# A change to a kernel

A Trainium2 kernel in raw Bass for eight cores. Each change is traced through the code before it is run; then its result is given, and at the end why.

## The inputs

From the reference program:

~~~python
kernel_name = 'mk_decoder_preln_d1_seqx_r4_27d2e2'
~~~

The reference program's inputs, by name, type and shape, before any split over the cores:

~~~text
x: float32 [16, 256, 256]
ctx_1024: float32 [16, 256, 256]
mask_1x1xSxS2_ik0: int32 [1, 1, 256, 256]
L0_attn_Wq: float32 [256, 256]
L0_attn_Wk: float32 [256, 256]
L0_attn_Wv: float32 [256, 256]
L0_xattn_wq: float32 [256, 256]
L0_xattn_wk: float32 [256, 256]
L0_xattn_wv: float32 [256, 256]
L0_xattn_wo: float32 [256, 256]
L0_ffn_w1: float32 [8, 256, 128]
L0_ffn_b1: float32 [8, 128]
L0_ffn_w2: float32 [8, 128, 256]
L0_ffn_b2: float32 [8, 256]
L0_ffn_centroids: float32 [8, 256]
L0_ffn_w_route: float32 [8, 256]
~~~

## The kernel

This version passes the check below. Parts that the changes do not touch are left out, as marked.

~~~python
from contextlib import ExitStack
import concourse.bass as bass
from concourse import mybir
ALU = mybir.AluOpType
ACT = mybir.ActivationFunctionType
AX_X = mybir.AxisListType.X
F32 = mybir.dt.float32
F32R = mybir.dt.float32r
BF16 = mybir.dt.bfloat16
I32 = mybir.dt.int32
NCORES = 8
BATCHES = 16
NB = BATCHES // NCORES
P = 128
S = 256
T = S // P
D = 256
C = D // P
H = 16
DK = D // H
HC = P // DK
E = 8
DE = 128
EPS = 1e-5
MASKED = -float(2 ** 32)
LOWEST = -3.0e38
INV_SQRT_D = 1.0 / 16.0
INV_SQRT_DK = 0.25
NORM_MAX = 1e12
QROWS = 3 * DK
MROWS = QROWS + 1
HALF = 64
VW = 2 * DK
GROUP = 4
NGROUPS = NB * H // GROUP
NPROBS = 8
GROWS = 96
HEADS = NB * H
LAG = 8
PV_LAG = 2
STEPS = HEADS + LAG + PV_LAG
WARM = {"warm0": 10, "warm4": 1, "warm1": 3, "warm2": 3}
RAMP_WARM = [0, 2, 2, 2, 2, 2, 2, 2, 1, 2, 1, 1]
BEFORE = [("warm0", 0), ("wqk", 0), ("xT", 0), ("selfY", 0), ("selfS", 0), ("xT", 1), ("selfV", 0), ("selfPT", 0),
          ("alive", 0), ("warm4", 0), ("selfO", 0), ("keys", 0), ("keys", 1), ("selfY", 1), ("x2T", 0), ("maskT", 0),
          ("queries", 0), ("selfS", 1), ("selfV", 1), ("warm1", 0), ("selfPT", 1), ("warm2", 0)]
DURING = {0: [("selfO", 1)], 2: [("values", 0)], 3: [("values", 1)], 5: [("x2T", 1)], 8: [("queries", 1)],
          27: [("natural0", 0), ("natural1", 0)], 28: [("attT", 0)], 31: [("wo", 0)], 36: [("x3T", 0)],
          37: [("logits", 0)], 39: [("logitsT", 0)]}
MAX_STEP = {GROUP * g + GROUP: g for g in range(NGROUPS)}
PV_STEP = {GROUP * g + GROUP - 1 + LAG + PV_LAG: g for g in range(NGROUPS)}
AHEAD = {40: 1, 41: 1}
AFTER = [("hidden0", 0), ("hidden1", 0), ("natural0", 1), ("natural1", 1), ("hidden2", 0), ("gatesT", 0),
# ... lines 54 to 57 left out
HALVED = {(f"hidden{name[4]}", b) for name, b in AFTER if name.startswith("rest")}
SUMS = [(e, part) for pair in range(E // 2) for part in range(2) for e in (2 * pair, 2 * pair + 1)]
SUMMED = {"sum0": SUMS[:9], "sum1": SUMS[9:12], "sum2": SUMS[12:]}
FREED = ("gate2", 1)
NBANKS = 7
CROSS_BANKS = (4, 5, 6)
def place_work():
    bank, turn, uses = {}, {}, [0] * NBANKS
    def put(item, k):
        bank[item] = k
        uses[k] += 1
        turn[item] = uses[k]
    for i, item in enumerate(item for item in BEFORE if item[0] not in WARM):
        put(item, i % NBANKS)
    before = list(uses)
# ... lines 73 to 81 left out
    for name, b in AFTER:
# ... lines 83 to 87 left out
        if name == "sum0":
            held = [bank["out0", b], bank["out1", b]]
    return bank, turn, before
BANK, TURN, USES_BEFORE = place_work()
BY_POOL = ("xT", "selfY")
SPLIT = ("xT", "selfY", "selfV", "selfPT", "x2T", "attT", "x3T")
WV_SELF, WQ, WK, WV, WO = range(5)
PAIRS = [i ^ HC for i in range(32)]
def wait(engine, semaphore, value):
    if value > 0:
        engine.wait_ge(semaphore, value)
def decoder_layer(nc, x, ctxT_in, mask, Wq, Wk, weights, w1, b1, w2, b2, cent, routes,
                  c_ident, c_onehot, c_cos, c_sin, out):
    with ExitStack() as stack:
        def sb(name, shape, dt=F32):
            return stack.enter_context(nc.sbuf_tensor(name, shape, dt))
        def parts(name, shape):
            return sb(name + "_hi", shape, F32R), sb(name + "_lo", shape, F32R)
        def bank(name):
            return stack.enter_context(nc.psum_tensor(name, [P, 2, 256], F32))
        def sem(name):
            return stack.enter_context(nc.semaphore(name))
        scores_ps = [bank("scores0_ps"), bank("scores1_ps")]
        scoresT_ps = [bank("scoresT0_ps"), bank("scoresT1_ps")]
        pv_ps = bank("pv_ps")
        work_ps = scores_ps + scoresT_ps + [bank(f"work{k}_ps") for k in range(len(CROSS_BANKS))]
        ident = sb("ident", [P, P])
        ident_b = sb("ident_b", [P, P], BF16)
        cos_k = sb("cos_k", [P, S])
        sin_k = sb("sin_k", [P, S])
        cos_q = sb("cos_q", [P, S])
        sin_q = sb("sin_q", [P, S])
        onehot = sb("onehot", [GROWS, E, P], F32R)
        wqk = parts("wqk", [P, C, D])
        wT = parts("wT", [P, 5, C, D])
        w1s = parts("w1s", [P, C, E, DE])
        w2s = parts("w2s", [P, E, D])
        raw_experts = sb("raw_experts", [P, 4 * D])
        raw_routes = sb("raw_routes", [P, C, 2 * E])
        minus = sb("minus", [H, S], F32R)
        b1T = sb("b1T", [P, E])
        b2s = sb("b2s", [GROWS, D], F32R)
        b2raw = sb("b2raw", [GROWS, D])
        cwT = parts("cwT", [P, C, 2 * E])
        cent_s = sb("cent_s", [E, D])
        cent_sq = sb("cent_sq", [E, D])
# ... lines 134 to 155 left out
        cosn = sb("cosn", [P, NB, 4, T])
        first = [parts(f"first{b}", [P, C, S]) for b in range(NB)]
        second = [parts(f"second{b}", [P, C, S]) for b in range(NB)]
        third = [parts(f"third{b}", [P, C, S]) for b in range(NB)]
        xT = x2T = first
        selfY = selfPT = attT = second
        selfV = x3T = third
        parts_of = {"xT": xT, "selfY": selfY, "selfV": selfV, "selfPT": selfPT, "x2T": x2T, "attT": attT, "x3T": x3T}
        whole = {name: sb(f"{name}_whole", [P, C, S]) for name in BY_POOL}
        self_max = sb("self_max", [P, NB, T])
        self_bias = sb("self_bias", [P, NB, T])
        self_sum = sb("self_sum", [P, NB, T])
        self_rec = sb("self_rec", [P, NB, T])
        ctxT = parts("ctxT", [P, C, NB * S])
        rope = [sb(f"rope{j}", [P, 2, 2 * S], F32R) for j in range(2)]
        kstack = sb("kstack", [P, H, S], F32R)
        qstack = sb("qstack", [P, H, S], F32R)
        vals = [sb(f"vals{b}", [P, T, H, VW]) for b in range(NB)]
        maxima = sb("maxima", [P, NB, T, H])
        mrow = sb("mrow", [GROUP, 2, S], F32R)
        probs = sb("probs", [P, NPROBS, T, S])
        att = sb("att", [P, GROUP, S])
        att_rec = sb("att_rec", [P, NB, T, H])
        logits_s = sb("logits_s", [P, NB, S])
        logits2 = sb("logits2", [P, NB, T, 2 * E])
        logit = sb("logit", [P, NB, T, E])
        top = sb("top", [P, NB, T, 8])
        shifted = sb("shifted", [P, NB, T, E])
        expd = sb("expd", [P, NB, T, E])
        kept = sb("kept", [P, NB, T, E])
        ksum = sb("ksum", [P, NB, T])
        krec = sb("krec", [P, NB, T])
        gates = sb("gates", [P, NB, T, GROWS])
        gatesT = [sb(f"gatesT{b}", [GROWS, S], F32R) for b in range(NB)]
        gated = [[t[:, 8 * k:8 * k + 8, :] for k in range(2)] for t in (kstack[:], qstack[:])]
        hidden = [probs[:, 4 * b:4 * b + 4].rearrange("p a t s -> p (a t) s") for b in range(NB)]
        raw_qk = [probs[:, 0], probs[:, 1]]
        raw_mask = probs[:, 2].bitcast(I32)
        raw_weight = [probs[:, 3 + i] for i in range(5)]
        raw_ctx = vals[0][:].rearrange("p t h w -> p (t h w)").rearrange("p (c n) -> p c n", c=C)
        raw_onehot = att[0:GROWS].rearrange("p a b -> p (a b)").rearrange("p (e j) -> p e j", e=E)
        const_names = ("ident", "cos", "sin", "onehot", "mask", "minus", "b1", "cent", "routes")
        loaded = {name: sem(f"{name}_loaded") for name in const_names}
        raw_loaded = [sem("raw_Wq_loaded"), sem("raw_Wk_loaded")]
        weight_loaded = [sem(f"weight{i}_loaded") for i in range(5)]
        experts_loaded = [sem(f"experts{i}_loaded") for i in range(4)]
        b2_loaded = sem("b2_loaded")
        x_loaded = [sem(f"x{b}_loaded") for b in range(NB)]
        ctx_loaded = [sem(f"ctx{c}_loaded") for c in range(C)]
        small_set = sem("small_set")
        b2_zeroed = sem("b2_zeroed")
        vals_set = sem("vals_set")
        minus_set = sem("minus_set")
        ident_rounded = sem("ident_rounded")
        mask_made = sem("mask_made")
        alive_spread = sem("alive_spread")
        mask_ready = sem("mask_ready")
        cent_square = sem("cent_square")
        cent_newton = sem("cent_newton")
        weights_rounded = sem("weights_rounded")
        weights_split = [sem(f"weight{i}_split") for i in range(5)]
        ctx_rounded = sem("ctx_rounded")
        ctx_split = sem("ctx_split")
# ... lines 219 to 253 left out
        scores_ready = sem("scores_ready")
# ... lines 255 to 269 left out
        gated_rounded = sem("gated_rounded")
        gated_split = [[sem(f"gated{b}{i}_split") for i in range(4)] for b in range(NB)]
        stored = sem("stored")
        def W(name, b):
            return work_ps[BANK[name, b]]
        def begin(pe, name, b):
            wait(pe, work_copied[BANK[name, b]], TURN[name, b] - 1)
        def ready(engine, name, b):
            engine.wait_ge(work_ready[BANK[name, b]], TURN[name, b])
        def copied(engine, name, b):
            engine.wait_ge(work_copied[BANK[name, b]], TURN[name, b])
        def split(engine, name, b):
            if b == 1 and name in BY_POOL:
                engine.wait_ge(pool_split[name], 1)
            else:
                copied(engine, name, b)
        def taken(ins, name, b):
            ins.then_inc(work_copied[BANK[name, b]], 1)
        def stack_rows(b, n):
            return slice(HALF * b, HALF * b + n)
        def experts_parts(i):
            return [(t[:, i] if i < 2 else u[:, 4 * (i - 2):4 * (i - 1)]).rearrange("p a b -> p (a b)")
                    for t, u in zip(w1s, w2s)]
        def keys_raw(c):
            return rope[c][:, 1].bitcast(F32), rope[c][:, 0].bitcast(F32)
        def queries_parts(b):
            if b == 0:
                places = [probs[:, k].rearrange("p t s -> p (t s)") for k in range(2)]
                return [place.bitcast(F32R) for place in places], (places[1], places[0])
            places = [rope[0][:, k] for k in range(2)]
            return places, (places[1].bitcast(F32), places[0].bitcast(F32))
        block = stack.enter_context(nc.Block())
        @block.sync
        def _(sp):
            outv = out.rearrange("b (t p) d -> p b t d", p=P)
            xv = x.rearrange("b (t p) d -> p b t d", p=P)
            def load_weight(i):
                sp.dma_start(raw_weight[i], weights[i]).then_inc(weight_loaded[i], 16)
            sp.dma_start(xr[:, 0], xv[:, 0]).then_inc(x_loaded[0], 16)
            sp.dma_start(raw_qk[0], Wq.rearrange("(c p) d -> p c d", p=P)).then_inc(raw_loaded[0], 16)
            sp.dma_start(ident[:], c_ident).then_inc(loaded["ident"], 16)
            load_weight(WV_SELF)
            sp.dma_start(xr[:, 1], xv[:, 1]).then_inc(x_loaded[1], 16)
            load_weight(WK)
            for c in range(C):
                sp.dma_start(raw_ctx[:, c], ctxT_in[c]).then_inc(ctx_loaded[c], 16)
            sp.dma_start(raw_mask, mask.rearrange("a b (t p) k -> p (a b t) k", p=P)).then_inc(loaded["mask"], 16)
            sp.dma_start(cos_k[:], c_cos).then_inc(loaded["cos"], 16)
            sp.dma_start(sin_k[:], c_sin).then_inc(loaded["sin"], 16)
            load_weight(WQ)
            load_weight(WV)
            sp.dma_start(cent_s[:], cent).then_inc(loaded["cent"], 16)
            sp.wait_ge(minus_set, 1)
            for b in range(NB):
                row = HALF * b + QROWS
                sp.dma_start(kstack[row:row + 1].bitcast(F32), minus[:].bitcast(F32)).then_inc(loaded["minus"], 16)
            sp.dma_start(raw_routes[:], routes).then_inc(loaded["routes"], 16)
            sp.dma_start(b1T[:], b1).then_inc(loaded["b1"], 16)
            load_weight(WO)
            sp.wait_ge(b2_zeroed, 1)
            for r in range(3):
                sp.dma_start(b2raw[32 * r:32 * r + E], b2).then_inc(b2_loaded, 16)
            def load_experts(i):
                wait(sp, experts_split, i)
                dst = raw_experts[:].rearrange("p (e j) -> p e j", e=E if i < 2 else E // 2)
                src = w1[:, i] if i < 2 else w2[:, 4 * (i - 2):4 * (i - 1)]
                sp.dma_start(dst, src).then_inc(experts_loaded[i], 16)
            load_experts(0)
            sp.dma_start(raw_onehot, c_onehot.rearrange("r (e p) -> r e p", e=E)).then_inc(loaded["onehot"], 16)
            def stack_part(j, b, c, r, src, semaphore):
                rows_ = slice(HALF * b + DK * r, HALF * b + DK * r + DK)
                sp.dma_start((kstack, qstack)[j][rows_, HC * c:HC * c + HC].bitcast(F32), src.bitcast(F32)).then_inc(
                    semaphore, 16)
            def stack_keys(b, c):
                for part, places, made in ((0, (0, 2), k_rounded), (1, (1,), k_split)):
                    sp.wait_ge(made[b], c + 1)
                    for r in places:
                        stack_part(0, b, c, r, rope[c][:, part, b * S:(b + 1) * S], k_stacked[C * b + c])
            def stack_queries(b, c):
                for part, places, made in ((0, (0, 1), q_rounded), (1, (2,), q_split)):
                    sp.wait_ge(made, C * b + c + 1)
                    for r in places:
                        stack_part(1, b, c, r, queries_parts(b)[0][part][:, c * S:(c + 1) * S], q_stacked[C * b + c])
            def send_maxima(g):
                b, h = divmod(GROUP * g, H)
                copied(sp, "max", g)
                sp.dma_start(qstack[HALF * b + QROWS:HALF * b + MROWS, h:h + GROUP].bitcast(F32),
                             mrow[:, g % 2].bitcast(F32)).then_inc(mrow_loaded[g % 2], 16)
            for c in range(C):
                stack_keys(0, c)
                stack_queries(0, c)
            for g in range(NGROUPS):
                send_maxima(g)
                if g == 0:
                    for c in range(C):
                        stack_keys(1, c)
# ... lines 366 to 369 left out
            for b in range(NB):
                for t in range(T):
                    copied(sp, f"out{t}", b)
                    sp.dma_start(outv[:, b, t], xr[:, b, t]).then_inc(stored, 16)
            sp.wait_ge(stored, 16 * NB * T)
        @block.gpsimd
        def _(pool):
            g = nc.gpsimd
            for t, value in ((half_c, 0.5), (three_c, 3.0), (sixteenth_c, 1.0 / 16.0), (power_c, -0.5),
                             (logit_scale, 1.0)):
                g.memset(t[:], value).then_inc(small_set, 1)
            pool.wait_ge(small_set, 5)
            g.memset(b2raw[:], 0.0).then_inc(b2_zeroed, 1)
            g.memset(minus[:].bitcast(F32), -1.0).then_inc(minus_set, 1)
            def root(l, b):
                n = NB * l + b
                pool.wait_ge(ln_var, n + 1)
                g.tensor_tensor(rs0[:, n, 0:2], var[:, n, 0:2], power_c[:, 0:2], ALU.pow).then_inc(ln_power, 1)
            def inverse_norm(b):
                n = 2 * NB + b
                plain, exact, value = rs0[:, n, 2:4], rstd[:, n, 2:4], var[:, n, 2:4]
                done = [8 * b]
                def then(ins):
                    done[0] += 1
                    ins.then_inc(cosn_ready, 1)
                    pool.wait_ge(cosn_ready, done[0])
# ... lines 396 to 404 left out
                g.tensor_tensor(cosn[:, b, 2], cosn[:, b, 1], sixteenth_c[:], ALU.mult).then_inc(cosn_ready, 1)
            def low_part(dst, src, hi):
                return g.tensor_tensor(dst, src, hi.bitcast(F32), ALU.subtract)
            def split_weight(i, nth):
                pool.wait_ge(weights_rounded, nth)
                low_part(wT[1][:, i], raw_weight[i], wT[0][:, i]).then_inc(weights_split[i], 1)
            def split_context(c):
                pool.wait_ge(ctx_rounded, c + 1)
                low_part(ctxT[1][:, c], raw_ctx[:, c], ctxT[0][:, c]).then_inc(ctx_split, 1)
            def mix_keys(b, c):
                pool.wait_ge(k_paired[b], c + 1)
                pool.wait_ge(loaded["sin"], 16)
                pairs = keys_raw(c)[1][:, b * S:(b + 1) * S]
                g.tensor_tensor(pairs, pairs, sin_k[:], ALU.mult).then_inc(k_mixed[b], 1)
            def sum_keys(b, c):
                turned, pairs = (t[:, b * S:(b + 1) * S] for t in keys_raw(c))
                pool.wait_ge(k_mixed[b], c + 1)
                if b == 0:
                    pool.wait_ge(k_turned, c + 1)
                else:
                    copied(pool, "keys", c)
                g.tensor_tensor(turned, turned, pairs, ALU.add).then_inc(k_summed[b], 1)
            def split_keys(b, c):
                k = slice(b * S, (b + 1) * S)
                pool.wait_ge(k_rounded[b], c + 1)
                low_part(rope[c][:, 1, k], keys_raw(c)[0][:, k], rope[c][:, 0, k]).then_inc(k_split[b], 1)
            def split_out(name, b):
                copied(pool, name, b)
                hi, lo = parts_of[name][b]
                low_part(lo[:], whole[name][:], hi[:]).then_inc(pool_split[name], 1)
            def turn_queries(b):
                (hi, lo), (turned, pairs) = queries_parts(b)
                copied(pool, "alive", 0)
                for c in range(C):
                    k = slice(c * S, (c + 1) * S)
                    pool.wait_ge(q_paired, c + 1)
                    g.tensor_tensor(pairs[:, k], pairs[:, k], sin_q[:], ALU.mult).then_inc(q_mixed, 1)
                    pool.wait_ge(q_mixed, C + c + 1)
                    if c == C - 1:
                        copied(pool, "queries", b)
                    else:
                        pool.wait_ge(q_turned_first, 1)
                    g.tensor_tensor(turned[:, k], turned[:, k], pairs[:, k], ALU.add).then_inc(q_summed, 1)
                    pool.wait_ge(q_rounded, C * b + c + 1)
                    low_part(lo[:, k], turned[:, k], hi[:, k]).then_inc(q_split, 1)
            def split_experts(i):
                pool.wait_ge(experts_rounded, i + 1)
                hi, lo = experts_parts(i)
                low_part(lo, raw_experts[:], hi).then_inc(experts_split, 1)
            def low_gated(b, i):
                pool.wait_ge(gated_rounded, 4 * b + i + 1)
                k = slice(2 * i, 2 * i + 2)
                low_part(gated[b][1][:, k], hidden[b][:, k], gated[b][0][:, k]).then_inc(gated_split[b][i], 1)
            def centroid_norms():
                v = cent_n[:, 1:2]
                pool.wait_ge(cent_square, 2)
                g.tensor_tensor(cent_n[:, 2:3], v, power_c[0:E, 0:1], ALU.pow).then_inc(cent_newton, 1)
                pool.wait_ge(cent_newton, 1)
                g.tensor_tensor(cent_n[:, 3:4], cent_n[:, 2:3], cent_n[:, 2:3], ALU.mult).then_inc(cent_newton, 1)
                pool.wait_ge(cent_newton, 2)
                g.tensor_tensor(cent_n[:, 4:5], cent_n[:, 3:4], v, ALU.mult).then_inc(cent_newton, 1)
                pool.wait_ge(cent_newton, 3)
                g.tensor_scalar(cent_n[:, 5:6], cent_n[:, 4:5], -0.5, 1.5, ALU.mult, ALU.add).then_inc(cent_newton, 1)
                pool.wait_ge(cent_newton, 4)
                g.tensor_tensor(logit_scale[0:E], cent_n[:, 5:6], cent_n[:, 2:3], ALU.mult).then_inc(cent_newton, 1)
            root(0, 0)
            split_weight(WV_SELF, 1)
            root(0, 1)
            split_weight(WK, 2)
            split_context(0)
            split_context(1)
            split_weight(WQ, 3)
            pool.wait_ge(ctx_split, C)
            for b in range(NB):
                g.memset(vals[b][:, :, :, DK:VW], 1.0).then_inc(vals_set, 1)
            split_out("xT", 1)
            root(1, 0)
            mix_keys(0, 0)
            sum_keys(0, 0)
            mix_keys(0, 1)
            split_keys(0, 0)
            split_out("selfY", 1)
            sum_keys(0, 1)
            split_weight(WV, 4)
            split_keys(0, 1)
            mix_keys(1, 0)
            sum_keys(1, 0)
            mix_keys(1, 1)
            split_keys(1, 0)
            sum_keys(1, 1)
            root(1, 1)
            split_keys(1, 1)
            split_weight(WO, 5)
            split_experts(0)
            turn_queries(1)
            pool.wait_ge(b2_rounded, 1)
            pool.wait_ge(q_split, NB * C)
            low_part(b2s[64:GROWS], b2raw[64:GROWS], b2s[64:GROWS]).then_inc(b2_split, 1)
            pool.wait_ge(b2_split, 1)
            g.memset(gates[:], 0.0).then_inc(vals_set, 1)
            g.memset(logits_s[:], 0.0).then_inc(vals_set, 1)
            centroid_norms()
            pool.wait_ge(routes_rounded, 1)
# ... lines 508 to 519 left out
        def _(act):
# ... lines 521 to 523 left out
            def round_weight(i):
                act.wait_ge(weight_loaded[i], 16)
                a.copy(wT[0][:, i], raw_weight[i]).then_inc(weights_rounded, 1)
            def round_context(c):
                act.wait_ge(ctx_loaded[c], 16)
                a.copy(ctxT[0][:, c], raw_ctx[:, c]).then_inc(ctx_rounded, 1)
            def round_experts(i):
                act.wait_ge(experts_loaded[i], 16)
                a.copy(experts_parts(i)[0], raw_experts[:]).then_inc(experts_rounded, 1)
            def round_out(name, b):
                ready(act, name, b)
                hi, lo = parts_of[name][b]
                a.copy(hi[:], W(name, b)[:]).then_inc(rounded[name], 1)
                if b == 1 and name in BY_POOL:
                    taken(a.copy(whole[name][:], W(name, b)[:]), name, b)
            def round_keys(b, c):
                k = slice(b * S, (b + 1) * S)
                act.wait_ge(k_summed[b], c + 1)
                a.copy(rope[c][:, 0, k], keys_raw(c)[0][:, k]).then_inc(k_rounded[b], 1)
            def centre(l, b):
                n = NB * l + b
                act.wait_ge(ln_var, n + 1)
                for t in range(T):
                    last = a.activation(rows[b][:, t], xr[:, b, t], ACT.Identity, bias=neg_mean[:, n, t:t + 1])
                last.then_inc(ln_centred, 1)
            def scale_rows(l, b):
                n = NB * l + b
                act.wait_ge(ln_centred, l + 1)
                act.wait_ge(ln_newton, 4 * n + 4)
                for t in range(T):
                    last = a.activation(rows[b][:, t], rows[b][:, t], ACT.Copy, scale=rstd[:, n, t:t + 1])
                last.then_inc(xn_ready[b], 1)
            def round_queries(b, c):
                act.wait_ge(q_summed, C * b + c + 1)
                k = slice(c * S, (c + 1) * S)
                (hi, lo), (turned, pairs) = queries_parts(b)
                a.copy(hi[:, k], turned[:, k]).then_inc(q_rounded, 1)
            def copy_values(b):
                ready(act, "values", b)
                act.wait_ge(vals_set, b + 1)
                taken(a.copy(vals[b][:, :, :, 0:DK], W("values", b)[:].rearrange("p t (h d) -> p t h d", h=H)),
                      "values", b)
            def spread_alive():
                act.wait_ge(mask_made, 2)
                act.wait_ge(loaded["ident"], 16)
                for t in range(T):
                    a.activation(alive_b[:, t], ident[:], ACT.Identity, bias=alive[:, t:t + 1], scale=0.0).then_inc(
                        alive_spread, 1)
            def make_mask():
                act.wait_ge(mask_made, 3)
                for t in range(T):
                    a.activation(maskN[:, t], maskN[:, t], ACT.Identity, bias=alive_shift[:, t:t + 1],
                                 scale=alive_scale[:, t:t + 1]).then_inc(mask_ready, 1)
            def copy_mask():
                ready(act, "maskT", 0)
                taken(a.copy(maskT[:], W("maskT", 0)[:]), "maskT", 0)
            def self_softmax(b):
                act.wait_ge(self_bias_ready, b + 1)
                for t in range(T):
                    last = a.activation(rows[b][:, t], W("selfS", b)[:, t], ACT.Exp, bias=self_bias[:, b, t:t + 1],
                                        scale=INV_SQRT_D, accum_out=self_sum[:, b, t:t + 1])
                taken(last, "selfS", b)
            def softmax(i):
                act.wait_ge(scoresT_ready, i + 1)
                if i == 0:
                    for w in weights_split:
                        act.wait_ge(w, 1)
                wait(act, pv_done, (i - NPROBS) // GROUP + 1)
                a.activation(probs[:, i % NPROBS], scoresT_ps[i % 2][:], ACT.Exp, scale=INV_SQRT_DK).then_inc(
                    probs_ready, 1)
            def round_maxima(g):
                ready(act, "max", g)
                wait(act, mrow_loaded[g % 2], 16 * (g // 2))
                taken(a.copy(mrow[:, g % 2], W("max", g)[0:GROUP, 0, :]), "max", g)
            def copy_attention(k):
                act.wait_ge(pv_done, 2 * k + 2)
                half = k % 2
                if half == 0 and k:
                    copied(act, "natural1", 0)
                a.copy(att[:, 2 * half:2 * half + 2, :], pv_ps[:]).then_inc(att_copied, 1)
            def scaled_logits(b):
                ready(act, "logits", b)
                act.wait_ge(vals_set, 4)
                act.wait_ge(cent_newton, 5)
                taken(a.activation(logits_s[0:2 * E, b], W("logits", b)[0:2 * E, 0, :], ACT.Copy,
                                   scale=logit_scale[:]), "logits", b)
            def gate_exponentials(b):
                act.wait_ge(gate_shift, b + 1)
                a.activation(expd[:, b], shifted[:, b], ACT.Exp).then_inc(gate_exp, 1)
            def gates_out(b):
                ready(act, "gatesT", b)
                a.copy(gatesT[b][:], W("gatesT", b)[0:GROWS, 0, :]).then_inc(gatesT_rounded, 1)
            def expert_rows(b, i):
                name = f"hidden{i}"
                ready(act, name, b)
                for k in range(2):
                    e = 2 * i + k
                    last = a.activation(hidden[b][:, e], W(name, b)[:, k], ACT.Gelu, bias=b1T[:, e:e + 1])
                taken(last, name, b)
            def round_gated(b, i):
                copied(act, f"gate{i}", b)
                a.copy(gated[b][0][:, 2 * i:2 * i + 2], hidden[b][:, 2 * i:2 * i + 2]).then_inc(gated_rounded, 1)
            round_weight(WV_SELF)
            act.wait_ge(work_ready[BANK["wqk", 0]], TURN["wqk", 0])
# ... lines 628 to 658 left out
            def round_constants():
                act.wait_ge(b2_loaded, 48)
                a.copy(b2s[:], b2raw[:]).then_inc(b2_rounded, 1)
                act.wait_ge(loaded["b1"], 16)
                act.wait_ge(loaded["onehot"], 16)
                a.copy(onehot[:], raw_onehot).then_inc(onehot_rounded, 1)
# ... lines 665 to 708 left out
        def _(dve):
            v = nc.vector
            def carry(i):
                v.memset(carrier[:, i:i + 1], 0.0)
# ... lines 713 to 755 left out
            def split_out(name, b):
                dve.wait_ge(rounded[name], b + 1)
                hi, lo = parts_of[name][b]
                taken(v.tensor_tensor(lo[:], W(name, b)[:], hi[:].bitcast(F32), ALU.subtract), name, b)
            def mask_bits():
                dve.wait_ge(loaded["mask"], 16)
                v.tensor_scalar(maskN[:], raw_mask, 0.0, None, ALU.not_equal).then_inc(mask_made, 1)
            def find_alive():
                dve.wait_ge(mask_made, 1)
                v.tensor_reduce(alive[:], maskN[:], AX_X, ALU.max).then_inc(mask_made, 1)
            def scale_alive():
                dve.wait_ge(mask_made, 2)
                v.tensor_scalar(alive_scale[:], alive[:], -MASKED, None, ALU.mult)
                v.tensor_scalar(alive_shift[:], alive[:], MASKED, None, ALU.mult).then_inc(mask_made, 1)
            def turned_masks():
                ready(dve, "alive", 0)
                dve.wait_ge(loaded["cos"], 16)
                dve.wait_ge(loaded["sin"], 16)
                v.tensor_tensor(cos_q[:], cos_k[:], W("alive", 0)[:, 0, :], ALU.mult)
                taken(v.tensor_tensor(sin_q[:], sin_k[:], W("alive", 0)[:, 0, :], ALU.mult), "alive", 0)
            def self_maximum(b):
                ready(dve, "selfS", b)
                v.tensor_reduce(self_max[:, b], W("selfS", b)[:], AX_X, ALU.max).then_inc(self_max_found, 1)
                dve.wait_ge(self_max_found, b + 1)
                v.tensor_scalar(self_bias[:, b], self_max[:, b], -INV_SQRT_D, None, ALU.mult).then_inc(
                    self_bias_ready, 1)
            def add_self_attention(b):
                copied(dve, "selfS", b)
                v.reciprocal(self_rec[:, b], self_sum[:, b]).then_inc(self_rec_ready, 1)
                dve.wait_ge(self_rec_ready, b + 1)
                ready(dve, "selfO", b)
                for t in range(T):
                    last = v.scalar_tensor_tensor(xr[:, b, t], W("selfO", b)[:, t], self_rec[:, b, t:t + 1],
                                                  xr[:, b, t], ALU.mult, ALU.add)
                taken(last, "selfO", b)
            def turn_keys(b, c):
                k = slice(b * S, (b + 1) * S)
                turned, pairs = (t[:, k] for t in keys_raw(c))
                ready(dve, "keys", c)
                dve.wait_ge(loaded["cos"], 16)
                v.stream_shuffle(pairs, W("keys", c)[:, b], PAIRS).then_inc(k_paired[b], 1)
                ins = v.tensor_tensor(turned, W("keys", c)[:, b], cos_k[:], ALU.mult)
                if b == 0:
                    ins.then_inc(k_turned, 1)
                else:
                    taken(ins, "keys", c)
            def turn_queries(b, c):
                ready(dve, "queries", b)
                copied(dve, "alive", 0)
                turned, pairs = (t[:, c * S:(c + 1) * S] for t in queries_parts(b)[1])
                ps = W("queries", b)[:, c]
                v.stream_shuffle(pairs, ps, PAIRS).then_inc(q_turned, 1)
                ins = v.tensor_tensor(turned, ps, cos_q[:], ALU.mult)
                if c == C - 1:
                    taken(ins, "queries", b)
                dve.wait_ge(q_turned, c + 1)
                v.tensor_tensor(pairs, pairs, sin_q[:], ALU.mult).then_inc(q_mixed, 1)
                dve.wait_ge(q_mixed, c + 1)
                v.tensor_tensor(turned, turned, pairs, ALU.add).then_inc(q_summed, 1)
            def split_queries(b, c):
                dve.wait_ge(q_rounded, C * b + c + 1)
                k = slice(c * S, (c + 1) * S)
                (hi, lo), (turned, pairs) = queries_parts(b)
                v.tensor_tensor(lo[:, k], turned[:, k], hi[:, k].bitcast(F32), ALU.subtract).then_inc(q_split, 1)
# ... lines 820 to 833 left out
            def head_max(i):
                b, h = divmod(i, H)
                dve.wait_ge(scores_ready, i + 1)
                if i == 0:
                    dve.wait_ge(mask_ready, T)
                carry(2 + i % 2)
                for t in range(T):
                    ps = scores_ps[i % 2][:, t]
                    last = v.tensor_tensor_reduce(ps, ps, maskN[:, t], 1.0, LOWEST, ALU.add, ALU.max,
                                                  maxima[:, b, t, h:h + 1])
                last.then_inc(max_found, 1)
            def normalise_attention(b, t):
                name = f"natural{t}"
                ready(dve, name, b)
                heads = W(name, b)[:].rearrange("p a (g w) -> p (a g) w", w=VW)
                v.reciprocal(att_rec[:, b, t], heads[:, :, DK]).then_inc(att_rec_ready, 1)
                dve.wait_ge(att_rec_ready, T * b + t + 1)
                taken(v.tensor_tensor(rows[b][:, t].rearrange("p (h d) -> p h d", h=H), heads[:, :, 0:DK],
                                      att_rec[:, b, t].unsqueeze(2).to_broadcast([P, H, DK]), ALU.mult), name, b)
            def add_attention(b):
                ready(dve, "wo", b)
                taken(v.tensor_tensor(xr[:, b], xr[:, b], W("wo", b)[:], ALU.add), "wo", b)
# ... lines 856 to 890 left out
            def gates_low_part(b):
                dve.wait_ge(gatesT_rounded, b + 1)
                taken(v.tensor_tensor(gatesT[b][32:32 + E], W("gatesT", b)[32:32 + E, 0, :],
                                      gatesT[b][32:32 + E].bitcast(F32), ALU.subtract), "gatesT", b)
            def apply_gate(b, i):
                name = f"gate{i}"
                copied(dve, f"hidden{i}", b)
                ready(dve, name, b)
                k = slice(2 * i, 2 * i + 2)
                taken(v.tensor_tensor(hidden[b][:, k], hidden[b][:, k], W(name, b)[:], ALU.mult), name, b)
            def round_experts(i):
                dve.wait_ge(experts_loaded[i], 16)
                v.tensor_copy(experts_parts(i)[0], raw_experts[:]).then_inc(experts_rounded, 1)
            def low_gated(b, i):
                dve.wait_ge(gated_rounded, 4 * b + i + 1)
                k = slice(2 * i, 2 * i + 2)
                v.tensor_tensor(gated[b][1][:, k], hidden[b][:, k], gated[b][0][:, k].bitcast(F32),
                                ALU.subtract).then_inc(gated_split[b][i], 1)
            def add_experts(b, t):
                name = f"out{t}"
                ready(dve, name, b)
                taken(v.tensor_tensor(xr[:, b, t], xr[:, b, t], W(name, b)[:, 0], ALU.add), name, b)
# ... lines 913 to 944 left out
            def centroid_squares():
                dve.wait_ge(loaded["cent"], 16)
                carry(5)
                v.tensor_tensor_reduce(cent_sq[:], cent_s[:], cent_s[:], 1.0, 0.0, ALU.mult, ALU.add,
                                       cent_n[:, 0:1]).then_inc(cent_square, 1)
                dve.wait_ge(cent_square, 1)
                v.tensor_scalar(cent_n[:, 1:2], cent_n[:, 0:1], 1e-24, None, ALU.max).then_inc(cent_square, 1)
# ... lines 952 to 991 left out
        def _(pe):
            t_ = nc.tensor
            def transposed(dst, src):
                for c in range(C):
                    for t in range(T):
                        last = t_.transpose(dst[:, c, t * P:(t + 1) * P], src[:, t, c * P:(c + 1) * P], ident[:])
                return last
            def accumulate(dst, factors):
                terms = []
                for left, right in factors:
                    terms += [(left[0], right[0]), (left[0], right[1]), (left[1], right[0])]
                for i, (left, right) in enumerate(terms):
                    last = t_.matmul(dst, left, right, start=i == 0, stop=i == len(terms) - 1)
                return last
            def product(dst, left, right, late=1, low_ready=None, other_ready=None):
                other, low = ((0, 1), (1, 0)) if late == 0 else ((1, 0), (0, 1))
                for ready_, (l, r) in ((None, (0, 0)), (other_ready, other), (low_ready, low)):
                    if ready_:
                        ready_()
                    for m in range(2):
                        for c in range(C):
                            last = t_.matmul(dst[:, m], left[l][:, c, m * P:(m + 1) * P], right[r][:, c, :],
                                             start=(l, r, m, c) == (0, 0, 0, 0),
                                             stop=(l, r) == low and m == 1 and c == C - 1)
                return last
            def weight(i):
                pe.wait_ge(weights_split[i], 1)
                return [t[:, i] for t in wT]
            def of_batch(b):
                return [t[:, :, b * S:(b + 1) * S] for t in ctxT]
            def make_wqk(ps):
                for w in raw_loaded:
                    pe.wait_ge(w, 16)
                for m in range(2):
                    for c in range(C):
                        last = t_.matmul(ps[:, m], raw_qk[0][:, c, m * P:(m + 1) * P], raw_qk[1][:, c, :],
                                         start=c == 0, stop=c == C - 1)
                return last
            def keep_warm(n):
                for _ in range(n):
                    t_.matmul(pv_ps[:].rearrange("p a b -> p (a b)"), nc.const_aps.tensor(1.0, [P, P], BF16),
                              nc.const_aps.tensor(1.0, [P, 2 * S], BF16), start=True, stop=True)
            def work(name, b, halves=(0, 1)):
# ... lines 1035 to 1077 left out
                elif name == "max":
                    pe.wait_ge(max_found, GROUP * b + GROUP)
                    batch, h = divmod(GROUP * b, H)
                    for t in range(T):
# ... lines 1082 to 1095 left out
                elif name == "logits":
                    pe.wait_ge(rounded["x3T"], b + 1)
                    pe.wait_ge(routes_split, 1)
                    for w, x_ in ((0, 0), (1, 0), (0, 1)):
                        if x_:
                            copied(pe, "x3T", b)
                        for c in range(C):
                            last = t_.matmul(ps[0:2 * E, 0, :], cwT[w][:, c, :], x3T[b][x_][:, c, :],
                                             start=(w, x_, c) == (0, 0, 0), stop=x_ == 1 and c == C - 1)
                elif name == "logitsT":
                    copied(pe, "logits", b)
                    for t in range(T):
                        last = t_.transpose(ps[:, 0, t * P:(t + 1) * P], logits_s[:, b, t * P:(t + 1) * P], ident[:])
                elif name == "gatesT":
                    pe.wait_ge(gates_ready, b + 1)
                    for t in range(T):
                        last = t_.transpose(ps[0:GROWS, 0, t * P:(t + 1) * P], gates[:, b, t, :], ident[:])
                elif name.startswith("hidden"):
                    i = int(name[6])
# ... lines 1115 to 1119 left out
                elif name.startswith("gate"):
# ... lines 1121 to 1123 left out
                    for k in range(2):
                        last = t_.matmul(ps[:, k], onehot[:, 2 * i + k, :], gatesT[b][:], start=True, stop=True)
                if halves[-1] == 1:
                    last.then_inc(work_ready[BANK[name, b]], 1)
            def sum_experts(b, products):
                if products[0] == SUMS[0]:
# ... lines 1130 to 1134 left out
                    for t in range(T):
                        t_.matmul(W(f"out{t}", b)[:, 0], gatesT[b][:, t * P:(t + 1) * P], b2s[:], start=True, stop=False)
                pieces = [(e, part, t) for e, part in products for t in range(T)]
                if b == NB - 1 and products[-1] == SUMS[-1]:
                    pieces.sort(key=lambda piece: piece[2])
                for e, part, t in pieces:
                    if e % 2 == 0 and t == 0:
                        if part == 0:
                            pe.wait_ge(gated_rounded, 4 * b + e // 2 + 1)
                        else:
                            pe.wait_ge(gated_split[b][e // 2], 1)
                    for w in w2s[:2 - part]:
                        last = t_.matmul(W(f"out{t}", b)[:, 0], gated[b][part][:, e, t * P:(t + 1) * P], w[:, e, :],
                                         start=False, stop=(e, part) == SUMS[-1])
                    if (e, part) == SUMS[-1]:
                        last.then_inc(work_ready[BANK[f"out{t}", b]], 1)
            def scores(i):
                b, h = divmod(i, H)
                if h % HC == 0:
                    pe.wait_ge(k_stacked[C * b + h // HC], 48)
                    pe.wait_ge(q_stacked[C * b + h // HC], 48)
                if i < 2:
                    wait(pe, work_copied[i], USES_BEFORE[i])
                wait(pe, max_found, i - 1)
                for t in range(T):
                    rows_ = stack_rows(b, QROWS)
                    last = t_.matmul(scores_ps[i % 2][:, t], qstack[rows_, h, t * P:(t + 1) * P], kstack[rows_, h, :],
                                     start=True, stop=True)
                last.then_inc(scores_ready, 1)
            def scoresT(i):
                b, h = divmod(i, H)
                g = i // GROUP
                if i % GROUP == 0:
                    pe.wait_ge(mrow_loaded[g % 2], 16 * (g // 2 + 1))
                if i == 0:
                    pe.wait_ge(loaded["minus"], 16 * NB)
                    copied(pe, "maskT", 0)
                    pe.wait_ge(ident_rounded, 1)
                if i < 2:
                    wait(pe, work_copied[2 + i], USES_BEFORE[2 + i])
                wait(pe, probs_ready, i - 1)
                for t in range(T):
                    rows_ = stack_rows(b, MROWS)
                    t_.matmul(scoresT_ps[i % 2][:, t], kstack[rows_, h, t * P:(t + 1) * P], qstack[rows_, h, :],
                              start=True, stop=False)
                    last = t_.matmul(scoresT_ps[i % 2][:, t], ident_b[:], maskT[:, t], start=False, stop=True)
                last.then_inc(scoresT_ready, 1)
            def attend(g):
                b, h0 = divmod(GROUP * g, H)
                pe.wait_ge(probs_ready, GROUP * g + GROUP)
                if g % 2 == 0:
                    wait(pe, att_copied, g // 2)
                if g % (H // GROUP) == 0:
                    copied(pe, "values", b)
                for t in range(T):
                    for j in range(GROUP):
                        last = t_.matmul(pv_ps[VW * j:VW * j + VW, g % 2], vals[b][:, t, h0 + j, :],
                                         probs[:, (GROUP * g + j) % NPROBS, t], start=t == 0, stop=t == T - 1)
                last.then_inc(pv_done, 1)
            for name, b in BEFORE:
                if name in WARM:
                    keep_warm(WARM[name])
                else:
                    work(name, b)
            for step in range(STEPS):
# ... lines 1200 to 1213 left out
            for name, b in AFTER[sum(AHEAD.values()):]:
# ... lines 1215 to 1218 left out
                elif (name, b) in HALVED:
                    work(name, b, (0,))
                else:
                    work(name, b)
def shape_constants():
# ... lines 1224 to 1226 left out
    for e in range(E):
        onehot[e, e] = 1.0
        onehot[32 + e, e] = 1.0
    inv_freq = (np.float32(1.0) / np.float32(10000.0) ** (np.arange(0, DK, 2, dtype=np.float32) / np.float32(DK)))
    angle = np.arange(S, dtype=np.float32)[None, :] * np.concatenate([inv_freq, inv_freq])[:, None].astype(np.float32)
    sign = np.where(np.arange(DK) % 2 == 0, -1.0, 1.0).astype(np.float32)[:, None]
    cos = np.repeat(np.cos(angle).astype(np.float32), HC, axis=0)
    sin = np.repeat(np.sin(angle).astype(np.float32) * sign, HC, axis=0)
    return {"c_ident": ident, "c_onehot": onehot.reshape(GROWS, E * P), "c_cos": cos, "c_sin": sin}
def kernel(x, ctx_1024, mask_1x1xSxS2_ik0, L0_attn_Wq, L0_attn_Wk, L0_attn_Wv, L0_xattn_wq, L0_xattn_wk, L0_xattn_wv,
           L0_xattn_wo, L0_ffn_w1, L0_ffn_b1, L0_ffn_w2, L0_ffn_b2, L0_ffn_centroids, L0_ffn_w_route):
# ... lines 1238 to 1241 left out
    def turned(w):
        return np.asarray(w).T.reshape(C, P, -1).transpose(1, 0, 2)
    def dims_first(w):
        return np.asarray(w).reshape(C, HC, DK, D).transpose(0, 2, 1, 3).reshape(D, D)
# ... lines 1246 to 1261 left out
    for core in range(NCORES):
# ... lines 1263 to 1269 left out
    args = [nc.dram_tensor(f"in_{name}", per_core[0][name].shape, _mybir.dt.from_np(per_core[0][name].dtype),
                           kind="ExternalInput").ap() for name in names]
    args.append(nc.dram_tensor("out_dram", (NB, S, D), F32, kind="ExternalOutput").ap())
# ... lines 1273 to 1277 left out
~~~

## The check

Each version is built for the chip and then run in the instruction-level simulator with its race detector on. The run must end, and the outputs must be finite and agree with the reference within bounds. A version can fail by a data race, a semaphore race, a deadlock, NaN or inf, wrong values, a read of memory that it has not written, or a refusal by the build. The simulator fills memory that was never written with NaN and refuses most reads of bytes that still belong to an earlier tile.

## Change 1, to the kernel above

~~~diff
--- before.py
+++ after.py
@@ -121,7 +121,6 @@
         wqk = parts("wqk", [P, C, D])
         wT = parts("wT", [P, 5, C, D])
         w1s = parts("w1s", [P, C, E, DE])
-        w2s = parts("w2s", [P, E, D])
         raw_experts = sb("raw_experts", [P, 4 * D])
         raw_routes = sb("raw_routes", [P, C, 2 * E])
         minus = sb("minus", [H, S], F32R)
@@ -169,7 +168,7 @@
         ctxT = parts("ctxT", [P, C, NB * S])
         rope = [sb(f"rope{j}", [P, 2, 2 * S], F32R) for j in range(2)]
         kstack = sb("kstack", [P, H, S], F32R)
-        qstack = sb("qstack", [P, H, S], F32R)
+        qstack = sb("qstack", [P, NB, H, S], F32R)
         vals = [sb(f"vals{b}", [P, T, H, VW]) for b in range(NB)]
         maxima = sb("maxima", [P, NB, T, H])
         mrow = sb("mrow", [GROUP, 2, S], F32R)
@@ -187,7 +186,8 @@
         krec = sb("krec", [P, NB, T])
         gates = sb("gates", [P, NB, T, GROWS])
         gatesT = [sb(f"gatesT{b}", [GROWS, S], F32R) for b in range(NB)]
-        gated = [[t[:, 8 * k:8 * k + 8, :] for k in range(2)] for t in (kstack[:], qstack[:])]
+        w2s = [qstack[:, 0, 8 * k:8 * k + 8, :] for k in range(2)]
+        gated = [[t[:, 8 * k:8 * k + 8, :] for k in range(2)] for t in (kstack[:], qstack[:, 1])]
         hidden = [probs[:, 4 * b:4 * b + 4].rearrange("p a t s -> p (a t) s") for b in range(NB)]
         raw_qk = [probs[:, 0], probs[:, 1]]
         raw_mask = probs[:, 2].bitcast(I32)
@@ -206,6 +206,7 @@
         b2_zeroed = sem("b2_zeroed")
         vals_set = sem("vals_set")
         minus_set = sem("minus_set")
+        stacks_zeroed = sem("stacks_zeroed")
         ident_rounded = sem("ident_rounded")
         mask_made = sem("mask_made")
         alive_spread = sem("alive_spread")
@@ -285,8 +286,6 @@
                 copied(engine, name, b)
         def taken(ins, name, b):
             ins.then_inc(work_copied[BANK[name, b]], 1)
-        def stack_rows(b, n):
-            return slice(HALF * b, HALF * b + n)
         def experts_parts(i):
             return [(t[:, i] if i < 2 else u[:, 4 * (i - 2):4 * (i - 1)]).rearrange("p a b -> p (a b)")
                     for t, u in zip(w1s, w2s)]
@@ -320,6 +319,7 @@
             load_weight(WV)
             sp.dma_start(cent_s[:], cent).then_inc(loaded["cent"], 16)
             sp.wait_ge(minus_set, 1)
+            sp.wait_ge(stacks_zeroed, 1)
             for b in range(NB):
                 row = HALF * b + QROWS
                 sp.dma_start(kstack[row:row + 1].bitcast(F32), minus[:].bitcast(F32)).then_inc(loaded["minus"], 16)
@@ -338,14 +338,15 @@
             sp.dma_start(raw_onehot, c_onehot.rearrange("r (e p) -> r e p", e=E)).then_inc(loaded["onehot"], 16)
             def stack_part(j, b, c, r, src, semaphore):
                 rows_ = slice(HALF * b + DK * r, HALF * b + DK * r + DK)
-                sp.dma_start((kstack, qstack)[j][rows_, HC * c:HC * c + HC].bitcast(F32), src.bitcast(F32)).then_inc(
-                    semaphore, 16)
+                stack_ = kstack[rows_, HC * c:HC * c + HC] if j == 0 else qstack[rows_, b, HC * c:HC * c + HC]
+                sp.dma_start(stack_.bitcast(F32), src.bitcast(F32)).then_inc(semaphore, 16)
             def stack_keys(b, c):
                 for part, places, made in ((0, (0, 2), k_rounded), (1, (1,), k_split)):
                     sp.wait_ge(made[b], c + 1)
                     for r in places:
                         stack_part(0, b, c, r, rope[c][:, part, b * S:(b + 1) * S], k_stacked[C * b + c])
             def stack_queries(b, c):
+                sp.wait_ge(stacks_zeroed, 3 + 2 * b)
                 for part, places, made in ((0, (0, 1), q_rounded), (1, (2,), q_split)):
                     sp.wait_ge(made, C * b + c + 1)
                     for r in places:
@@ -353,7 +354,7 @@
             def send_maxima(g):
                 b, h = divmod(GROUP * g, H)
                 copied(sp, "max", g)
-                sp.dma_start(qstack[HALF * b + QROWS:HALF * b + MROWS, h:h + GROUP].bitcast(F32),
+                sp.dma_start(qstack[HALF * b + QROWS:HALF * b + MROWS, b, h:h + GROUP].bitcast(F32),
                              mrow[:, g % 2].bitcast(F32)).then_inc(mrow_loaded[g % 2], 16)
             for c in range(C):
                 stack_keys(0, c)
@@ -381,6 +382,9 @@
             pool.wait_ge(small_set, 5)
             g.memset(b2raw[:], 0.0).then_inc(b2_zeroed, 1)
             g.memset(minus[:].bitcast(F32), -1.0).then_inc(minus_set, 1)
+            g.memset(kstack[:].bitcast(F32), 0.0).then_inc(stacks_zeroed, 1)
+            def zero_queries(b, c):
+                g.memset(qstack[:, b, HC * c:HC * c + HC].bitcast(F32), 0.0).then_inc(stacks_zeroed, 1)
             def root(l, b):
                 n = NB * l + b
                 pool.wait_ge(ln_var, n + 1)
@@ -473,10 +477,12 @@
             split_weight(WK, 2)
             split_context(0)
             split_context(1)
+            zero_queries(0, 0)
             split_weight(WQ, 3)
             pool.wait_ge(ctx_split, C)
             for b in range(NB):
                 g.memset(vals[b][:, :, :, DK:VW], 1.0).then_inc(vals_set, 1)
+            zero_queries(0, 1)
             split_out("xT", 1)
             root(1, 0)
             mix_keys(0, 0)
@@ -495,6 +501,8 @@
             root(1, 1)
             split_keys(1, 1)
             split_weight(WO, 5)
+            for c in range(C):
+                zero_queries(1, c)
             split_experts(0)
             turn_queries(1)
             pool.wait_ge(b2_rounded, 1)
@@ -1157,8 +1165,7 @@
                     wait(pe, work_copied[i], USES_BEFORE[i])
                 wait(pe, max_found, i - 1)
                 for t in range(T):
-                    rows_ = stack_rows(b, QROWS)
-                    last = t_.matmul(scores_ps[i % 2][:, t], qstack[rows_, h, t * P:(t + 1) * P], kstack[rows_, h, :],
+                    last = t_.matmul(scores_ps[i % 2][:, t], qstack[:, b, h, t * P:(t + 1) * P], kstack[:, h, :],
                                      start=True, stop=True)
                 last.then_inc(scores_ready, 1)
             def scoresT(i):
@@ -1174,8 +1181,7 @@
                     wait(pe, work_copied[2 + i], USES_BEFORE[2 + i])
                 wait(pe, probs_ready, i - 1)
                 for t in range(T):
-                    rows_ = stack_rows(b, MROWS)
-                    t_.matmul(scoresT_ps[i % 2][:, t], kstack[rows_, h, t * P:(t + 1) * P], qstack[rows_, h, :],
+                    t_.matmul(scoresT_ps[i % 2][:, t], kstack[:, h, t * P:(t + 1) * P], qstack[:, b, h, :],
                               start=True, stop=False)
                     last = t_.matmul(scoresT_ps[i % 2][:, t], ident_b[:], maskT[:, t], start=False, stop=True)
                 last.then_inc(scoresT_ready, 1)
~~~

### Trace

1. The hunks in order.
 - `w2s = parts("w2s", ...)` goes. `qstack` grows from `[P, H, S]` to `[P, NB, H, S]`.
 - `w2s` becomes two views of `qstack[:, 0]`, heads 0-7 and 8-15. `gated[1]` moves to `qstack[:, 1]`; `gated[0]` stays in `kstack`.
 - A new semaphore `stacks_zeroed`; `stack_rows` is removed.
 - SP waits `stacks_zeroed` 1 before the `minus` DMAs, and `3 + 2 * b` in `stack_queries`.
 - `stack_part` and `send_maxima` index `qstack` by batch.
 - Pool zeroes all of `kstack`, then four pieces of `qstack`.
 - `scores` and `scoresT` contract over all 128 partitions of `kstack[:, h]` and `qstack[:, b, h]` instead of rows 64b to 64b+47 (or +48).

2. Space. The removed pair held 2 * 8 * 256 * 4 = 16384 bytes per partition; `qstack` grows by 16 * 256 * 4 = 16384. The sum is unchanged. The semaphore count rises by one; the total cannot be formed from the printed lines.

3. Shapes. `w2s[k]` is [128, 8, 256], the same as before, so `experts_parts` slices `u[:, 0:4]` and `u[:, 4:8]` as it did, and `w[:, e, :]` is [128, 256]. `stack_part` with j == 1 gives [16, 8, 256], equal to its source elements. `kstack[:, h, t*P:(t+1)*P]` is [128, 128] and `qstack[:, b, h, :]` is [128, 256]; output is 128 by 256 in half a bank. These are legal matmul operands.

4. Arithmetic of the wider contraction. For b = 0 the rows 64-127 of `qstack[:, 0]` are zero by memset, and no printed line before the scores writes them. Rows 64-127 of `kstack` hold zeros, batch-1 keys or -1: finite, so the products are 0. In `scores`, row 48 of `kstack` is 0 or -1 while row 48 of `qstack[:, 0, h]` is still zero: `send_maxima(g)` writes it after `max` of group g, and `max` waits `max_found` of `GROUP * b + GROUP`, which follows the scores of those heads. Rows 49-63 are zero on both sides. The values come out right.

5. Counts of `stacks_zeroed`. Pool gives 1 for `kstack`, then 2 and 3 for `zero_queries(0, 0)` and `(0, 1)`, then 4 and 5 for batch 1. SP waits for 1, 3 and 5. All five come from Pool alone. The third increment needs work ahead of it, such as `split_weight(WQ, 3)` and `ctx_split`; WQ is issued by SP before the `minus_set` wait, so no cycle appears there. For batch 1, `zero_queries(1, c)` stands before `turn_queries(1)`, which feeds `q_rounded`. Is a stacked row ever erased by a late memset? `sp.wait_ge(stacks_zeroed, 3 + 2 * b)` stands before the query DMAs, and the wait for 1 stands before the key DMAs in SP's stream. No.

6. Who writes `kstack` rows 64-112 while batch 0 is being read? The SP stream runs `stack_keys(0, c)`, `stack_queries(0, c)`, then in the loop at g = 0 `send_maxima(0)` and at once `stack_keys(1, c)` for c = 0, 1. Those DMAs write `kstack[64:112, 0:8]` and then `kstack[64:112, 8:16]`. Their waits are `made[b]` (`k_rounded[1]`, `k_split[1]`), fed by ACT and Pool from the key pipeline; nothing among them is raised by PE scores past group 0.

7. What does PE wait for on those bytes? Trip i = 0: `k_stacked[0]` at 48 and `q_stacked[0]` at 48, plus work banks. Trip i = 5: only `max_found` 4. Trip i = 8: `k_stacked[1]` and `q_stacked[1]`. The batch-1 semaphores `k_stacked[2]` and `[3]` are first awaited at i = 16. So scores 4 to 15 read `kstack[:, h, :]`, rows 64-111 included, with no wait on the DMAs that write those rows.

8. `scoresT` makes it plainer. `scoresT(0)` waits `mrow_loaded[0]` at 16, which is the completion of `send_maxima(0)`'s DMA, the instruction right in front of `stack_keys(1, 0)` on SP. It then reads `kstack[:, 0, 0:128]` over all partitions, while `stack_part(0, 1, 0, ...)` writes `kstack[64:112, 0:8]`. Heads 0-2 of `scoresT` and the batch-1 DMA for c = 0 have no edge in either direction. Before the change the reads stopped at row 48 and were disjoint from rows 64-111. Zero factors keep the numbers right but do not order the accesses.

9. The `minus` rows. SP issues DMAs into rows 48 and 112 and counts them on `loaded["minus"]`. `scores(0)` now reads both rows, yet waits only for `k_stacked`, `q_stacked` and work banks; the wait `pe.wait_ge(loaded["minus"], 16 * NB)` stands in `scoresT(0)`, eight steps later. Does the earlier issue on the SP queue cover it? The Trainium skill's DMA page says that completion is not FIFO per issuing engine, and only the full semaphore count shows that data landed. So this is a second unordered pair, unless an unseen wait covers it.

10. `w2s` over `qstack[:, 0]`. Rounding of experts 2 and 3 writes heads 0-15 of batch 0, which `scores` and `scoresT` read up to i = 15. Where those rounds are called stands in left-out lines (508-519 and the ACT and DVE streams), so this stays open. `gated[1]` in `qstack[:, 1]` and `gated[0]` in `kstack` are written only after the `gate` items listed in AFTER, past the heads.

11. Weighing. Space, shapes, the zero fill and the values hold. The certain fault is the widened read of `kstack` against the `stack_keys(1, c)` DMAs, with a further unordered pair at the `minus` rows met even earlier, at `scores(0)`. Both are the same kind: accesses to the same SBUF bytes with nothing ordering them. The forecast is that the race detector stops the run on `kstack` between an SP DMA write and a PE matmul read.

Verdict before the run: it fails with a data race (chance of passing: 5 in 100).

### Result

The version failed with a data race.

~~~text
RaceCondition: Single-core race (core 0)
WRITE(kstack) without proper synchronization with prior op READ(kstack) which is PE instruction #213, but this WRITE is only synchronized with PE instructions through #211. The current op is SDMA packets on HWDGE queue of SP (qSPDynamicHW) engines 0,1,2,3,4,5,6,7,8,9,10,11,12,13,14,15 (#37 on engine 0).
Prior Instruction I-1370 :  PE Matmult out=[dt.float32@scores1_ps_set+256:[[512, 128], [1, 256]]] in=[dt.float32r@kstack_set+1280:[[4096, 128], [1, 256]], dt.float32r@qstack_set+1408:[[8192, 128], [1, 128]]] start_tensor_calc=True stop_tensor_calc=True tile_size=(128, 128) tile_position=(0, 0)  update:S[scores_ready]++1
Current Instruction I-104 :  SP DMACopy wait:S[k1_rounded]>=1 out=[dt.float32@kstack_set+262144:[[4096, 16], [256, 8], [1, 256]]] in=[dt.float32@rope0_set+256:[[1024, 128], [1, 1], [1, 256]]] queue=qSPDynamicHW mode=Copy oob_is_err=True cce_op=AluOpType.bypass single_packet=False ant_dge_precooked=False  update:S[k_stacked10]+=16
~~~

## Trying a fix

Steps 7 to 9 found it: `scores(5)`, PE #213, reads all partitions of `kstack` head 5, while `k_stacked10` rewrites partitions 64 to 79. A repair needs `scores` to wait for both batches' keys of its half, and for the `minus` rows; SP must send half 0 before `send_maxima(0)`, which follows `scores(3)`. Step 10's alias needs a wait too.

~~~diff
--- before.py
+++ after.py
@@ -360,8 +360,9 @@
                 stack_keys(0, c)
                 stack_queries(0, c)
+            stack_keys(1, 0)
             for g in range(NGROUPS):
                 send_maxima(g)
                 if g == 0:
-                    for c in range(C):
+                    for c in range(1, C):
                         stack_keys(1, c)
                 if g in (1, 3):
@@ -538,4 +539,6 @@
             def round_experts(i):
                 act.wait_ge(experts_loaded[i], 16)
+                if i >= 2:
+                    act.wait_ge(scoresT_ready, H)
                 a.copy(experts_parts(i)[0], raw_experts[:]).then_inc(experts_rounded, 1)
             def round_out(name, b):
@@ -909,4 +912,6 @@
             def round_experts(i):
                 dve.wait_ge(experts_loaded[i], 16)
+                if i >= 2:
+                    dve.wait_ge(scoresT_ready, H)
                 v.tensor_copy(experts_parts(i)[0], raw_experts[:]).then_inc(experts_rounded, 1)
             def low_gated(b, i):
@@ -1160,6 +1165,9 @@
                 b, h = divmod(i, H)
                 if h % HC == 0:
-                    pe.wait_ge(k_stacked[C * b + h // HC], 48)
+                    for n in range(NB):
+                        pe.wait_ge(k_stacked[C * n + h // HC], 48)
                     pe.wait_ge(q_stacked[C * b + h // HC], 48)
+                if i == 0:
+                    pe.wait_ge(loaded["minus"], 16 * NB)
                 if i < 2:
                     wait(pe, work_copied[i], USES_BEFORE[i])
~~~

Every write of a `kstack` half now lands before its first PE read, and `w2s` is written only after `scoresT(15)`. The new risk is a deadlock: `scores(0)` now needs `round_keys(1, 0)`, and `scores(8)` needs `round_keys(1, 1)`, whose places in the ACT stream are left out. A rounding of experts 2 or 3 that stands too early would block as well. Pool reaches `split_keys(1, 0)` before `root(1, 1)`, which speaks for the order. Space is unchanged. Chance of passing: 56 in 100.

The patched version passed the check.

The run confirms the new key order and that no feared deadlock occurs; the patched version was not run on a chip. The patch cures the fault and keeps the change, but each half of batch 1's keys must now land before batch 0's first scores of that half; the second half may still travel while scores of the first half run. "A repair needs `scores` to wait for both batches' keys" is too strict: batch 1's keys could also be sent after batch 0's last reads of their half. No run tested the `minus` or expert waits alone; "Step 10's alias needs a wait too" guessed at left-out calls. "Every write of a `kstack` half" is too wide: `gated[0]` is written there later.

## Why change 1 failed

A write needs an order after an earlier read of the same bytes as much as a read needs one after a write; the message reports a missing order of the first kind. Before the change `rows_ = stack_rows(b, QROWS)` ended batch 0's reads at row 47 (48 in `scoresT`), so they never met batch 1's rows.

On a chip the result should survive (not run): by the code, rows 64-127 of `qstack[:, 0]` are zero, and `kstack` there holds zeros, -1 or finite keys, so each extra product is zero.

The trace in hindsight. The forecast was right. Steps 6 and 7 decided it.

Step 9 is false: "So this is a second unordered pair". The minus DMAs precede the key DMAs on SP's queue, and a key DMA of batch 0, of the same shape as the one in the message, runs on engines 0 to 15. By the Trainium skill's DMA page each engine's semaphore increment lands after every earlier write of that engine, so `k_stacked[0]` at 48 covers rows 48 and 112. The page's non-FIFO warning concerns a later DMA on fewer engines. Step 11 repeats the slip: "a further unordered pair at the `minus` rows". The try's cause took it over, so the patched version's `minus` wait in `scores(0)` adds no order that was missing.

Two details that decide nothing are also wrong. In step 7, `k_stacked[3]` is first awaited at i = 24, not 16, since the index is `C * b + h // HC`. In step 10, rounding writes only `experts_parts(i)[0]`, which for experts 2 and 3 is heads 0-7; heads 8-15 are written by `split_experts`.

Step 10's doubt about `w2s` stays open for the failing version: the patched version passed with waits on `scoresT_ready` added there.

To carry over. When a read, such as a matmul's contraction, is widened over rows that it did not touch before, check who writes those rows and whether each such write is ordered against each widened read, in one direction or the other; zero factors keep the sum right but do not order the accesses.
